# A change to a kernel

A Trainium2 kernel in Tile for eight cores. Each change is traced through the code before it is run; then its result is given, and at the end why.

## The inputs

From the reference program:

~~~python
kernel_name = 'mk_seq_preln_d1_jaxref_r8_37118f'
~~~

The reference program's inputs, by name, type and shape, before any split over the cores:

~~~text
L0_attn_x: bfloat16 [8, 512, 128]
L0_attn_w_q: bfloat16 [128, 1024]
L0_attn_w_kv: bfloat16 [128, 2048]
L0_attn_w_out: bfloat16 [1024, 128]
L0_attn_b_out: bfloat16 [128]
L0_attn_sort_w: bfloat16 [1, 12, 128, 64]
L0_ffn_attn_nw: bfloat16 [128]
L0_ffn_attn_nb: bfloat16 [128]
L0_ffn_wg: bfloat16 [128, 8]
L0_ffn_inter_w: bfloat16 [8, 128, 512]
L0_ffn_inter_b: bfloat16 [8, 512]
L0_ffn_output_w: bfloat16 [8, 512, 128]
L0_ffn_output_b: bfloat16 [8, 128]
L0_ffn_res_inter_w: bfloat16 [128, 512]
L0_ffn_res_inter_b: bfloat16 [512]
L0_ffn_res_output_w: bfloat16 [512, 128]
L0_ffn_res_output_b: bfloat16 [128]
L0_ffn_res_coef: bfloat16 [128, 2]
~~~

## The kernel

This version passes the check below.

~~~python
import numpy as np
import ml_dtypes
from concourse import bass, mybir
DT = mybir.dt
ACT = mybir.ActivationFunctionType
ALU = mybir.AluOpType
AX = mybir.AxisListType
ENG = mybir.EngineType
NEG = -30000.0
ORDER = ((0, 0), (1, 0), (2, 0), (0, 1), (1, 1), (2, 1), (3, 0), (3, 1))
def input_shard_spec():
    return {"L0_attn_x": (("core_a", "core_b", "hbm"), None, None)}
def _consts():
    p = np.arange(128)
    ident = np.eye(128, dtype=np.float32)
    c = np.arange(64)
    u = (p % 32) // 8
    mask_s = np.where(((c[None, :] % 32) // 8) == u[:, None], 0.0, NEG)
    cb = c // 8
    d = cb[None, :] - u[:, None]
    mid = (d >= 0) & (d <= 2) & (c[None, :] < 48)
    first = mid & ~((p[:, None] < 32) & (c[None, :] < 8))
    last = mid & ~((p[:, None] >= 96) & (c[None, :] >= 40))
    ml = [np.where(m, 0.0, NEG) for m in (first, mid, last)]
    tri = (p[:, None] < p[None, :]).astype(np.float32)
    bf = ml_dtypes.bfloat16
    c1 = np.concatenate([ident.astype(bf).view(np.uint16), ident.astype(np.float16).view(np.uint16)], axis=1).view(bf)
    b16 = np.concatenate([-ident, mask_s] + ml + [tri, np.ones((128, 128)), -np.ones((128, 128))], axis=1).astype(bf)
    sel = np.zeros((128, 8, 128), np.float32)
    for e in range(8):
        sel[32 * (e % 4) + e, e, :] = 1.0
    bind = (p[:, None] // 8 == np.arange(16)[None, :]).astype(np.float32)
    rev = np.broadcast_to(8.0 - np.arange(8), (128, 8))
    f32 = np.concatenate([bind, rev, -np.ones((128, 128)), ident], axis=1)
    before = (np.arange(8)[None, :] < np.arange(8)[:, None]).astype(np.float32)
    return c1, b16, sel.reshape(128, 1024).astype(bf), f32.astype(np.float32), before.astype(np.float32)
def kernel(tc, ins, outs):
    nc = tc.nc
    F32, F16, BF = DT.float32, DT.float16, DT.bfloat16
    out = outs[0]
    c1_np, b16_np, sel_np, f32_np, before_np = _consts()
    c1_d = nc.inline_tensor(c1_np, name="c_c1")
    b16_d = nc.inline_tensor(b16_np, name="c_b16")
    sel_d = nc.inline_tensor(sel_np, name="c_sel")
    f32_d = nc.inline_tensor(f32_np, name="c_f32")
    bef_d = nc.inline_tensor(before_np, name="c_bef")
    pid = nc.sync.partition_id()
    with (
        tc.sbuf_pool(name="w", bufs=1) as W,
        tc.sbuf_pool(name="k", bufs=3) as K3,
        tc.psum_pool(name="ps", bufs=4) as PS,
        tc.psum_pool(name="pq", bufs=2) as PQ,
        tc.manual_schedule(engines={ENG.PE, ENG.Activation, ENG.DVE}),
    ):
        mm, act, V = nc.tensor.matmul, nc.scalar.activation, nc.vector
        def psum(shape=(128, 512), dtype=F32):
            return PS.tile(list(shape), dtype, tag="ps", name="ps")
        def pair():
            return PQ.tile([128, 2, 512], F32, tag="pq", name="pq")
        zz = W.tile([128, 512], BF, name="zz")
        V.memset(zz[:], 0.0)
        def warm(dst, n):
            for _ in range(n):
                mm(dst, zz[:, 0:128], zz[:, 0:dst.shape[1]], start=True, stop=True, skip_group_check=True)
        warm(pair()[:, 0], 8)
        x_sb = W.tile([128, 4, 128], BF, name="x_sb")
        nc.sync.dma_start(x_sb[:], ins["L0_attn_x"][0].rearrange("(t p) d -> p t d", p=128))
        c1 = W.tile([128, 256], BF, name="c1")
        nc.scalar.dma_start(c1[:], c1_d[:, :])
        wq = W.tile([128, 1024], BF, name="wq")
        nc.sync.dma_start(wq[:], ins["L0_attn_w_q"][:, :])
        wk = W.tile([128, 1024], BF, name="wk")
        nc.scalar.dma_start(wk[:], ins["L0_attn_w_kv"][:, 0:1024])
        cf = W.tile([128, f32_np.shape[1]], F32, name="cf")
        nc.sync.dma_start(cf[:], f32_d[:, :])
        nc.scalar.preload_act_table_set("natural_log_exp_and_others")
        sw = W.tile([128, 2, 6, 64], BF, name="sw")
        sw_src = ins["L0_attn_sort_w"][0].rearrange("(q h) (s e) v -> h e s q v", h=2, s=2)
        for s in range(2):
            for h2 in range(2):
                nc.sync.dma_start(sw[h2 * 64:(h2 + 1) * 64, s], sw_src[h2, :, s])
        cb = W.tile([128, b16_np.shape[1]], BF, name="cb")
        nc.sync.dma_start(cb[:], b16_d[:, :])
        wv = W.tile([128, 1024], BF, name="wv")
        nc.sync.dma_start(wv[:], ins["L0_attn_w_kv"][:, 1024:2048])
        wo = W.tile([128, 8, 128], BF, name="wo")
        nc.sync.dma_start(wo[:], ins["L0_attn_w_out"].rearrange("(c p) d -> p c d", p=128))
        wgb = W.tile([128, 10], BF, name="wgb")
        nwb = W.tile([128, 2], BF, name="nwb")
        rbi = W.tile([128, 4], BF, name="rbi")
        bob = W.tile([128, 128], BF, name="bob")
        x32 = W.tile([128, 4, 128], F32, name="x32")
        epsb = W.tile([128, 2], F32, name="epsb")
        nc.gpsimd.memset(epsb[:, 0:1], 1e-5)
        nc.gpsimd.memset(epsb[:, 1:2], 1e-17)
        nc.gpsimd.tensor_copy(x32[:], x_sb[:])
        nc.gpsimd.dma_start(bob[:], ins["L0_attn_b_out"][:].partition_broadcast(128))
        nc.gpsimd.dma_start(wgb[:, 0:8], ins["L0_ffn_wg"][:, :])
        nc.gpsimd.dma_start(wgb[:, 8:10], ins["L0_ffn_res_coef"][:, :])
        nc.gpsimd.dma_start(nwb[:, 0:1], ins["L0_ffn_attn_nw"][:].unsqueeze(1))
        nc.gpsimd.dma_start(nwb[:, 1:2], ins["L0_ffn_attn_nb"][:].unsqueeze(1))
        nc.gpsimd.dma_start(rbi[:], ins["L0_ffn_res_inter_b"].rearrange("(c p) -> p c", p=128))
        bef = W.tile([1, 8], F32, name="bef")
        nc.sync.dma_start(bef[:], bef_d[bass.ds(pid, 1), :])
        wr1 = W.tile([128, 512], BF, name="wr1")
        nc.sync.dma_start(wr1[:], ins["L0_ffn_res_inter_w"][:, :])
        selt = W.tile([128, 8, 128], BF, name="selt")
        nc.sync.dma_start(selt[:], sel_d[:, :].rearrange("p (e m) -> p e m", e=8))
        w1 = W.tile([128, 8, 512], BF, name="w1")
        nc.sync.dma_start(w1[:], ins["L0_ffn_inter_w"].rearrange("e m i -> m e i"))
        b1 = W.tile([128, 512], BF, name="b1")
        b2 = W.tile([128, 128], BF, name="b2")
        w2 = W.tile([128, 4, 8, 128], BF, name="w2")
        w2_src = ins["L0_ffn_output_w"].rearrange("e (c p) d -> p c e d", p=128)
        for c in range(4):
            nc.sync.dma_start(w2[:, c], w2_src[:, c])
        wr2 = W.tile([128, 4, 128], BF, name="wr2")
        nc.sync.dma_start(wr2[:], ins["L0_ffn_res_output_w"].rearrange("(c p) d -> p c d", p=128))
        ident = c1[:, 0:128]
        i16 = c1[:, 128:256].bitcast(F16)
        negid = cb[:, 0:128]
        mask_s = cb[:, 128:192]
        mask_l = [cb[:, 192 + 64 * i:256 + 64 * i] for i in range(3)]
        tri = cb[:, 384:512]
        ones16 = cb[:, 512:640]
        neg16 = cb[:, 640:768]
        bind = cf[:, 0:16]
        rev = cf[:, 16:24]
        neg1 = cf[:, 24:152]
        id32 = cf[:, 152:280]
        XA = W.tile([128, 13312], F16, name="XA")
        xnT = XA[:, 0:544]
        nc.gpsimd.memset(xnT[:, 0:8], 0.0)
        nc.gpsimd.memset(xnT[:, 520:544], 0.0)
        nc.gpsimd.memset(b1[:], 0.0)
        nc.gpsimd.memset(b2[:], 0.0)
        nc.sync.dma_start(b1[0:8], ins["L0_ffn_inter_b"][:, :])
        nc.sync.dma_start(b2[0:8], ins["L0_ffn_output_b"][:, :])
        nc.sync.dma_start(b2[8:9], ins["L0_ffn_res_output_b"][:].unsqueeze(0))
        fT = W.tile([128, 512], BF, name="fT")
        nc.gpsimd.memset(fT[:], 0.0)
        ohb = W.tile([128, 4, 128], BF, name="ohb")
        nc.gpsimd.memset(ohb[:], 0.0)
        nwf = W.tile([128, 2], F32, name="nwf")
        nc.gpsimd.tensor_copy(nwf[:], nwb[:])
        wg32 = W.tile([128, 10], F32, name="wg32")
        nc.gpsimd.tensor_copy(wg32[:], wgb[:])
        rbf = W.tile([128, 4], F32, name="rbf")
        nc.gpsimd.tensor_copy(rbf[:], rbi[:])
        xb32 = W.tile([128, 4, 128], F32, name="xb32")
        nc.gpsimd.tensor_tensor(xb32[:], x32[:], bob[:].unsqueeze(1).broadcast_to([128, 4, 128]), ALU.add)
        st = W.tile([128, 4, 6], F32, name="st")
        mv = W.tile([128, 4, 2], F32, name="mv")
        lnv = W.tile([128, 4], F32, name="lnv")
        rs = W.tile([128, 4], F32, name="rs")
        mr = W.tile([128, 4], F32, name="mr")
        rm2 = W.tile([128, 2, 4], F32, name="rm2")
        rhl = W.tile([128, 2, 2, 4], BF, name="rhl")
        brs = W.tile([128, 4, 4, 16], BF, name="brs")
        xn16 = W.tile([128, 4, 128], F16, name="xn16")
        for t in range(4):
            V.bn_stats(st[:, t], x_sb[:, t])
        for t in range(4):
            V.bn_aggr(mv[:, t], st[:, t])
        act(lnv[:], mv[:, :, 1], ACT.Ln, bias=epsb[:, 0:1])
        act(rs[:], lnv[:], ACT.Exp, scale=-0.5)
        V.tensor_tensor(rm2[:, 1], mv[:, :, 0], rs[:], ALU.mult)
        V.tensor_scalar(xn16[:, 0], x_sb[:, 0], mv[:, 0, 0:1], rs[:, 0:1], ALU.subtract, ALU.mult)
        V.tensor_copy(rm2[:, 0], rs[:])
        V.tensor_scalar(xn16[:, 1], x_sb[:, 1], mv[:, 1, 0:1], rs[:, 1:2], ALU.subtract, ALU.mult)
        V.tensor_copy(rhl[:, 0], rm2[:])
        V.tensor_scalar(xn16[:, 2], x_sb[:, 2], mv[:, 2, 0:1], rs[:, 2:3], ALU.subtract, ALU.mult)
        V.tensor_tensor(rhl[:, 1], rm2[:], rhl[:, 0], ALU.subtract)
        V.tensor_scalar(xn16[:, 3], x_sb[:, 3], mv[:, 3, 0:1], rs[:, 3:4], ALU.subtract, ALU.mult)
        V.tensor_tensor(brs[:], bind.unsqueeze(1).unsqueeze(1).broadcast_to([128, 4, 4, 16]),
                        rhl[:].rearrange("p a k t -> p (a k) t").unsqueeze(3).broadcast_to([128, 4, 4, 16]), ALU.mult)
        wqT = W.tile([128, 8, 128], BF, name="wqT")
        wkT = W.tile([128, 8, 128], BF, name="wkT")
        ptq = psum((128, 8, 128), BF)
        for j in range(8):
            nc.tensor.transpose(ptq[:, j], wq[:, j * 128:(j + 1) * 128], ident)
        nc.scalar.copy(wqT[:], ptq[:])
        ptk = psum((128, 8, 128), BF)
        for j in range(8):
            nc.tensor.transpose(ptk[:, j], wk[:, j * 128:(j + 1) * 128], ident)
        V.tensor_copy(wkT[:], ptk[:])
        ptx = psum((128, 512), F16)
        for t in range(4):
            nc.tensor.transpose(ptx[:, t * 128:(t + 1) * 128], xn16[:, t], i16)
        V.tensor_copy(xnT[:, 8:520], ptx[:])
        xTp = W.tile([128, 8, 64], F16, name="xTp")
        nc.scalar.copy(xTp[:], ptx[:].rearrange("p (v t) -> p t v", t=8))
        xbT = W.tile([128, 64], F32, name="xbT")
        pxb = psum()
        for hl in range(2):
            for t in range(4):
                mm(pxb[:, t * 16:(t + 1) * 16], x_sb[:, t], brs[:, 2 * hl, t], start=(hl == 0 and t == 0), stop=False, skip_group_check=True)
        for hl in range(2):
            mm(pxb[:, 0:64], neg16, brs[:, 2 * hl + 1].rearrange("p t b -> p (t b)"), start=False, stop=(hl == 1), skip_group_check=True)
        V.tensor_copy(xbT[:], pxb[:, 0:64])
        B32 = W.tile([128, 2, 6, 64], F32, name="B32")
        pb = [psum(), psum()]
        for q in range(6):
            for side, wT in ((0, wqT), (1, wkT)):
                for h2 in range(2):
                    rows = slice(h2 * 64, h2 * 64 + 64)
                    mm(pb[h2][:, q * 64:(q + 1) * 64], wT[rows, q + 2], sw[rows, side, q], start=(side == 0), stop=(side == 1), skip_group_check=True, tile_position=(h2 * 64, 0))
        for h2 in range(2):
            (V.tensor_copy if h2 else nc.scalar.copy)(B32[:, h2], pb[h2][:, 0:384].rearrange("p (q v) -> p q v", q=6))
        A = W.tile([128, 16, 128], F16, name="A")
        Aq = A[:, :].rearrange("p (q h) d -> p q h d", h=2)
        def emit_A(g, evs, mid=None):
            pa = [psum(), psum()]
            for j in range(4):
                for h2 in range(2):
                    rows = slice(h2 * 64, h2 * 64 + 64)
                    mm(pa[h2][:, j * 128:(j + 1) * 128], wqT[rows, 4 * g + j], wkT[rows, 4 * g + j], start=True, stop=True,
                       skip_group_check=True, tile_position=(h2 * 64, 0))
            for h2 in range(2):
                if h2 and mid:
                    mid()
                evs[h2](Aq[:, 4 * g:4 * g + 4, h2], pa[h2][:].rearrange("p (j d) -> p j d", j=4))
        emit_A(0, (nc.scalar.copy, nc.scalar.copy))
        xnP = W.tile([128, 4, 128], F16, name="xnP")
        ptp = psum((128, 4, 128), F16)
        for m in range(4):
            nc.tensor.transpose(ptp[:, m], xTp[:, 2 * m:2 * m + 2].rearrange("p t v -> p (t v)"), i16)
        nc.scalar.copy(xnP[:], ptp[:])
        pr = psum()
        for h2 in range(2):
            mm(pr[h2 * 64:h2 * 64 + 64, 0:384], xbT[:], B32[:, h2].rearrange("p q v -> p (q v)"), start=True, stop=True)
        prv = pr[:, 0:384].rearrange("p (q v) -> p q v", q=6)
        rm = [W.tile([128, 3], F32, name=f"rm{k}") for k in range(2)]
        rx = [W.tile([128, 3, 64], F32, name=f"rx{k}") for k in range(2)]
        rr = [W.tile([128, 3], F32, name=f"rr{k}") for k in range(2)]
        R16 = [W.tile([128, 3, 64], F16, name=f"R16{k}") for k in range(2)]
        RT = [W.tile([128, 3, 128], F16, name=f"RT{k}") for k in range(2)]
        G = W.tile([128, 16, 512], F16, name="G")
        def emit_G(k, on_v):
            pg = pair()
            for j in range(2):
                mm(pg[:, j], A[:, 2 * k + j], xnT[:, 8:520], start=True, stop=True)
            sc = 1.0 if k < 2 else 0.125
            if on_v is None:
                act(G[:, 2 * k], pg[:, 0], ACT.Copy, scale=sc)
                V.tensor_scalar(G[:, 2 * k + 1], pg[:, 1], sc, None, ALU.mult)
            elif on_v:
                V.tensor_scalar(G[:, 2 * k:2 * k + 2], pg[:], sc, None, ALU.mult)
            else:
                act(G[:, 2 * k:2 * k + 2], pg[:], ACT.Copy, scale=sc)
        Xv = XA[:, 544:544 + 6144].rearrange("p (h u t) -> p t h u", h=12, t=8)
        def emit_Xr(half, m):
            px = [psum(), psum()]
            for t2 in range(2):
                rows = slice(t2 * 64, t2 * 64 + 64)
                mm(px[t2][:, 0:384], xnP[rows, m], RT[half][rows].rearrange("p q u -> p (q u)"), start=True, stop=True, tile_position=(t2 * 64, 0))
            for t2 in range(2):
                (V.tensor_copy if t2 else nc.scalar.copy)(Xv[:, 2 * m + t2, half * 6:half * 6 + 6], px[t2][:, 0:384].rearrange("p (h u) -> p h u", h=6))
        def emit_RT(k):
            ptr = psum((128, 3, 128), F16)
            for q in range(3):
                for t2 in range(2):
                    nc.tensor.transpose(ptr[t2 * 64:t2 * 64 + 64, q], R16[k][:, q], i16)
            V.tensor_copy(RT[k][:], ptr[:])
        XT = W.tile([128, 4, 12, 128], F16, name="XT")
        def emit_XT(t, k, ev):
            pt = psum((128, 6, 128), F16)
            for j in range(6):
                o = 544 + (6 * k + j) * 512 + t * 128
                nc.tensor.transpose(pt[:, j], XA[:, o:o + 128], i16)
            ev(XT[:, t, 6 * k:6 * k + 6], pt[:])
        xs = W.tile([128, 2, 4, 128], F16, name="xs")
        def emit_xs():
            for s in range(2):
                pt = psum((128, 4, 128), F16)
                for t in range(4):
                    o = 32 * s + t * 128
                    nc.tensor.transpose(pt[:, t], xnT[:, o:o + 128], i16)
                V.tensor_copy(xs[:, s], pt[:])
        wvT = W.tile([128, 8, 128], BF, name="wvT")
        VO = W.tile([128, 16, 128], F16, name="VO")
        VOq = VO[:, :].rearrange("p (q h) d -> p q h d", h=2)
        def emit_wvT():
            pt = psum((128, 8, 128), BF)
            for j in range(8):
                nc.tensor.transpose(pt[:, j], wv[:, j * 128:(j + 1) * 128], ident)
            V.tensor_copy(wvT[:], pt[:])
        def emit_VO(g):
            pa = psum()
            h2, lo = g % 2, (g // 2) * 4
            rows = slice(h2 * 64, h2 * 64 + 64)
            for j in range(4):
                mm(pa[:, j * 128:(j + 1) * 128], wvT[rows, lo + j], wo[rows, lo + j], start=True, stop=True, skip_group_check=True)
            act(VOq[:, lo:lo + 4, h2], pa[:].rearrange("p (j d) -> p j d", j=4), ACT.Copy, scale=64.0)
        pk = [prv[:, 3 * k:3 * k + 3] for k in range(2)]
        def emit_R1(k):
            V.tensor_reduce(rm[k][:], pk[k], AX.X, ALU.max)
            V.tensor_scalar(rm[k][:], rm[k][:], 0.0, None, ALU.max)
            V.scalar_tensor_tensor(rx[k][:], pk[k], 0.0, rm[k][:].unsqueeze(2).broadcast_to([128, 3, 64]), ALU.max, ALU.subtract)
            act(rx[k][:], rx[k][:], ACT.Exp)
        def emit_R2(k):
            emit_R2a(k)
            emit_R2b(k)
        def emit_R2a(k):
            V.tensor_reduce(rr[k][:], rx[k][:], AX.X, ALU.add)
        def emit_R2b(k):
            V.reciprocal(rr[k][:], rr[k][:])
            V.tensor_tensor(R16[k][:], rx[k][:], rr[k][:].unsqueeze(2).broadcast_to([128, 3, 64]), ALU.mult)
        emit_R1(0)
        emit_G(0, False)
        emit_R1(1)
        emit_R2(0)
        emit_G(1, False)
        emit_RT(0)
        emit_Xr(0, 0)
        emit_Xr(0, 1)
        emit_G(2, False)
        emit_Xr(0, 2)
        emit_Xr(0, 3)
        emit_G(3, True)
        emit_A(1, (nc.scalar.copy, nc.scalar.copy))
        x1 = W.tile([128, 4, 128], F32, name="x1")
        psv, Ps, PTs, mxs, o16s, oTs = {}, {}, {}, {}, {}, {}
        pov = {}
        GRP = ((0, 6), (6, 11), (11, 16))
        def emit_S(i):
            t, half = ORDER[i]
            ps = psum()
            pv = ps[:].rearrange("p (h j) -> p h j", h=8)
            psv[i] = pv
            if half == 0:
                ml = mask_l[0 if t == 0 else 2 if t == 3 else 1]
                mm(pv[:, 0:4], ident, ml.unsqueeze(1).broadcast_to([128, 4, 64]), start=True, stop=False, skip_group_check=True)
                mm(pv[:, 4:8], ident, mask_s.unsqueeze(1).broadcast_to([128, 4, 64]), start=False, stop=False, skip_group_check=True)
            else:
                mm(pv, ident, mask_s.unsqueeze(1).broadcast_to([128, 8, 64]), start=True, stop=False, skip_group_check=True)
            for hh in range(8):
                h = half * 8 + hh
                for b in range(4):
                    rows = slice(b * 32, b * 32 + 32)
                    tok = t * 128 + b * 32
                    gl = G[:, h, tok:tok + 32]
                    if h < 4:
                        mm(pv[rows, hh, 0:48], gl, xnT[:, tok:tok + 48], start=False, stop=False, skip_group_check=True)
                    else:
                        d = 536 + (h - 4) * 512
                        keys = XA[:, 8 + tok:8 + tok + 2 * d].rearrange("p (s c) -> p s c", s=2)[:, :, 0:32]
                        mm(pv[rows, hh].rearrange("p (s c) -> p s c", s=2), gl, keys, start=False, stop=False, skip_group_check=True)
        def emit_M(i):
            mxs[i] = K3.tile([128, 8], BF, name="mx")
            V.tensor_reduce(mxs[i][:], psv[i], AX.X, ALU.max)
        def emit_XE(i):
            mm(psv[i], negid, mxs[i][:].unsqueeze(2).broadcast_to([128, 8, 64]), start=False, stop=True, skip_group_check=True)
            Ps[i] = K3.tile([128, 8, 64], F16, name="P")
            act(Ps[i][:], psv[i], ACT.Exp)
        Pn = {}
        sms = {}
        def emit_SUMa(i):
            sm = sms[i] = K3.tile([128, 2, 8], F32, name="sm")
            V.tensor_reduce(sm[:, 0], Ps[i][:], AX.X, ALU.add)
            if i == 7:
                emit_G2(0)
            V.reciprocal(sm[:, 1], sm[:, 0])
        def emit_SUMb(i):
            Pn[i] = K3.tile([128, 8, 64], F16, name="Pn")
            (V if i == 7 else nc.gpsimd).tensor_tensor(Pn[i][:], Ps[i][:], sms[i][:, 1].unsqueeze(2).broadcast_to([128, 8, 64]), ALU.mult)
        def emit_T(i):
            t, half = ORDER[i]
            if half == 0:
                PTs[t] = W.tile([128, 16, 2, 32], F16, name=f"PT{t}")
            V.transpose(PTs[t][:, half * 8:half * 8 + 8].rearrange("p h s q -> p (h s q)"), Pn[i][:].rearrange("p h j -> p (h j)"))
        def emit_AVm(i):
            t, half = ORDER[i]
            PT = PTs[t]
            if i in (5, 7):
                bk = [psum() for _ in range(4)]
            else:
                avs = [pair(), pair()]
                bk = [avs[b // 2][:, b % 2] for b in range(4)]
            B4 = [(b, slice(b * 32, b * 32 + 32)) for b in range(4)]
            def o(b, h0, h1):
                return bk[b][:, h0 * 32:h1 * 32].rearrange("p (h q) -> p h q", q=32)
            if half == 0:
                for s in range(2):
                    for b, rows in B4:
                        mm(o(b, 0, 4), xs[rows, s, t], PT[rows, 0:4, s], start=(s == 0), stop=False, skip_group_check=True, tile_position=(b * 32, 0))
            lo = 4 if half == 0 else 0
            for b, rows in B4:
                mm(o(b, lo, 8), xn16[rows, t], PT[rows, half * 8 + lo:half * 8 + 8, 0], start=(half == 1), stop=False, skip_group_check=True, tile_position=(b * 32, 0))
            for hh in range(lo, 8):
                h = half * 8 + hh
                for b, rows in B4:
                    mm(o(b, hh, hh + 1), XT[rows, t, h - 4], PT[rows, h:h + 1, 1], start=False, stop=(hh == 7), skip_group_check=True, tile_position=(b * 32, 0))
            avt[i] = bk if i in (5, 7) else avs
        avt = {}
        def emit_AVe(i, k, ev):
            t, half = ORDER[i]
            if half == 0 and k == 0:
                oTs[t] = W.tile([128, 16, 4, 32], F16, name=f"oT{t}")
            if i in (5, 7):
                for b in (2 * k, 2 * k + 1) if i == 5 else (k,):
                    ev(oTs[t][:, half * 8:half * 8 + 8, b], avt[i][b][:, 0:256].rearrange("p (h q) -> p h q", q=32))
                return
            dst = oTs[t][:, half * 8:half * 8 + 8, 2 * k:2 * k + 2].rearrange("p h b q -> p b h q")
            src = avt[i][k][:, :, 0:256].rearrange("p b (h q) -> p b h q", q=32)
            ev(dst, src)
        st2 = W.tile([128, 4, 6], F32, name="st2")
        mv2 = W.tile([128, 4, 2], F32, name="mv2")
        l2 = W.tile([128, 4, 2], F32, name="l2")
        rsz = W.tile([128, 4, 2], F32, name="rsz")
        z = W.tile([128, 4, 128], F32, name="z")
        a32 = W.tile([128, 512], F32, name="a32")
        a16 = W.tile([128, 512], BF, name="a16")
        base = W.tile([128, 4, 128], F32, name="base")
        bs = W.tile([128, 4, 2], F32, name="bs")
        lg = W.tile([128, 4, 10], F32, name="lg")
        pws = {}
        def emit_W(t, half):
            if half == 0:
                pws[t] = avt[2 * t + 2][1][:, 1, 256:384] if t in (1, 2) else psum()[:, 0:128]
            for h in range(half * 8, half * 8 + 8):
                mm(pws[t], oTs[t][:, h].rearrange("p b q -> p (b q)"), VO[:, h], start=(h == 0 and t not in (1, 2)), stop=(h == 15), skip_group_check=True)
        def emit_X1(t):
            V.scalar_tensor_tensor(x1[:, t], pws[t], 1.0 / 64.0, xb32[:, t], ALU.mult, ALU.add)
        def emit_B2(t):
            V.bn_stats(st2[:, t], x1[:, t])
        def emit_G2(t):
            V.bn_aggr(mv2[:, t], st2[:, t])
        def emit_L1(t):
            act(l2[:, t, 1:2], mv2[:, t, 1:2], ACT.Ln, bias=epsb[:, 1:2])
            act(rsz[:, t, 1:2], l2[:, t, 1:2], ACT.Exp, scale=-0.5)
        def emit_Z(t, eng):
            eng.tensor_scalar(z[:, t], x1[:, t], mv2[:, t, 0:1], rsz[:, t, 1:2], ALU.subtract, ALU.mult)
        def emit_rs1():
            act(l2[:, :, 0], mv2[:, :, 1], ACT.Ln, bias=epsb[:, 0:1])
            act(rsz[:, :, 0], l2[:, :, 0], ACT.Exp, scale=-0.5)
            nc.gpsimd.tensor_tensor(bs[:, :, 1], rsz[:, :, 0], mv2[:, :, 0], ALU.mult)
            nc.gpsimd.tensor_scalar(bs[:, :, 0], rsz[:, :, 0], 1.0, None, ALU.add)
        def emit_base():
            for t in range(4):
                nc.gpsimd.tensor_scalar(base[:, t], x1[:, t], bs[:, t, 0:1], bs[:, t, 1:2], ALU.mult, ALU.subtract)
        pzs = {}
        def emit_ZT(t):
            cols = slice(t * 128, t * 128 + 128)
            if t not in pzs:
                pzs[t] = avt[6][0][:, 1 - t, 256:512] if t < 2 else psum()[:, 0:256]
            pz = pzs[t]
            if t < 2:
                mm(pz[:, 0:128], z[:, t], id32, start=False, stop=True, is_transpose=True, skip_group_check=True)
            else:
                nc.tensor.transpose(pz[:, 0:128], z[:, t], id32)
            act(a32[:, cols], pz[:, 0:128], ACT.Identity, scale=nwf[:, 0:1], bias=nwf[:, 1:2])
            nc.gpsimd.tensor_copy(a16[:, cols], a32[:, cols])
        def emit_LG(t):
            pl = pzs[t]
            mm(pl[:, 128:138], a32[:, t * 128:(t + 1) * 128], wg32[:], start=(t > 1), stop=True, skip_group_check=True)
            nc.scalar.copy(lg[:, t], pl[:, 128:138])
        SC, VC = nc.scalar.copy, V.tensor_copy
        emit_S(0)
        emit_S(1)
        emit_R2a(1)
        emit_M(0)
        emit_R2b(1)
        emit_XE(0)
        emit_G(4, False)
        emit_M(1)
        emit_RT(1)
        emit_XE(1)
        emit_G(5, False)
        emit_SUMa(0)
        emit_SUMb(0)
        emit_Xr(1, 0)
        emit_S(2)
        emit_Xr(1, 1)
        emit_M(2)
        emit_XE(2)
        emit_G(6, False)
        emit_SUMa(1)
        emit_SUMb(1)
        emit_Xr(1, 2)
        emit_xs()
        emit_XT(0, 0, SC)
        emit_T(0)
        emit_G(7, False)
        emit_Xr(1, 3)
        emit_wvT()
        EXTRA = {3: ((emit_XT, 1, 0, SC), (emit_VO, 0)),
                 4: ((emit_XT, 2, 0, VC), (emit_VO, 1)),
                 5: ((emit_XT, 0, 1, SC), (emit_VO, 2)),
                 6: ((emit_XT, 1, 1, VC), (emit_VO, 3)),
                 7: ((emit_XT, 2, 1, VC), (emit_XT, 3, 0, SC), (emit_XT, 3, 1, VC))}
        for i in range(3, 8):
            emit_S(i)
            emit_M(i)
            if i > 3:
                emit_XE(i - 1)
            emit_SUMa(i - 1)
            emit_SUMb(i - 1)
            emit_T(i - 2)
            emit_AVm(i - 3)
            if i == 7:
                emit_XE(7)
            for k in range(2):
                emit_AVe(i - 3, k, SC)
            if i == 7:
                emit_W(0, 0)
                emit_W(0, 1)
                emit_X1(0)
                emit_B2(0)
            for f, *a in EXTRA[i]:
                f(*a)
        m8 = W.tile([128, 4], F32, name="m8")
        m2 = W.tile([128, 4], F32, name="m2")
        s8 = W.tile([128, 4], F32, name="s8")
        s2 = W.tile([128, 4], F32, name="s2")
        r8 = W.tile([128, 4], F32, name="r8")
        ex = W.tile([128, 4, 10], F32, name="ex")
        oh = W.tile([128, 4, 8], F32, name="oh")
        f9 = W.tile([128, 4, 9], F32, name="f9")
        g1 = W.tile([128, 4], F32, name="g1")
        ohT = W.tile([128, 512], BF, name="ohT")
        ae = W.tile([128, 8, 512], BF, name="ae")
        g = W.tile([128, 4, 512], BF, name="g")
        rg = W.tile([128, 4, 512], BF, name="rg")
        ohv = ohb[:].rearrange("p t (r c) -> p t r c", c=32)
        def bc(a, n):
            return a.unsqueeze(2).broadcast_to([128, a.shape[1], n])
        def gate_a(lo, hi, part=None):
            n = hi - lo
            sl = slice(lo, hi)
            if part in (None, 0):
                V.tensor_reduce(m8[:, sl], lg[:, sl, 0:8], AX.X, ALU.max)
            if part in (None, 1):
                V.tensor_tensor(oh[:, sl], lg[:, sl, 0:8], bc(m8[:, sl], 8), ALU.is_equal)
            if part in (None, 2):
                V.tensor_tensor(oh[:, sl], oh[:, sl], rev.unsqueeze(1).broadcast_to([128, n, 8]), ALU.mult)
        def gate_b(lo, hi):
            sl = slice(lo, hi)
            V.tensor_reduce(s8[:, sl], oh[:, sl], AX.X, ALU.max)
        def gate_c(lo, hi):
            n = hi - lo
            sl = slice(lo, hi)
            V.tensor_tensor(ohv[:, sl, :, 0:8], oh[:, sl].unsqueeze(2).broadcast_to([128, n, 4, 8]),
                            s8[:, sl].unsqueeze(2).unsqueeze(3).broadcast_to([128, n, 4, 8]), ALU.is_equal)
        def gate_d(lo, hi):
            pt = psum((128, 512), BF)
            for t in range(lo, hi):
                nc.tensor.transpose(pt[:, t * 128:(t + 1) * 128], ohb[:, t], ident)
            V.tensor_copy(ohT[:, lo * 128:hi * 128], pt[:, lo * 128:hi * 128])
        L = {}
        S2 = {}
        def sel(k, jj):
            cols = slice(k * 256, k * 256 + 256)
            for j in range(2 * jj, 2 * jj + 2):
                S2[k, j] = psum()
            for j in range(2 * jj, 2 * jj + 2):
                rows = slice(j * 32, j * 32 + 32)
                for r in range(2):
                    mm(S2[k, j][:, r * 256:(r + 1) * 256], selt[rows, r * 4 + j], ohT[rows, cols], start=(r == 0), stop=True,
                       tile_position=(j * 32, 0), skip_group_check=True)
        def ae_ev(k, j):
            cols = slice(k * 256, k * 256 + 256)
            aej = ae[:].rearrange("p (r j) c -> p j r c", j=4)[:, j, :, cols]
            V.tensor_tensor(aej, S2[k, j][:].rearrange("p (r c) -> p r c", r=2),
                            a16[:, cols].unsqueeze(1).broadcast_to([128, 2, 256]), ALU.mult)
        def l1_dst(k, c):
            return L[k][:, c // 2, (c % 2) * 256:(c % 2) * 256 + 256]
        def l1_bias(k, cs=range(4)):
            for c in cs:
                mm(l1_dst(k, c), b1[:, c * 128:(c + 1) * 128], ohT[:, k * 256:k * 256 + 256], start=(c % 2 == 0), stop=False, skip_group_check=True)
        def l1(k, j, cs=range(4)):
            for c in cs:
                for e in (j, j + 4):
                    mm(l1_dst(k, c), w1[:, e, c * 128:(c + 1) * 128], ae[:, e, k * 256:k * 256 + 256], start=False, stop=(e == 7), skip_group_check=True)
        def gelu(k):
            for m in range(2):
                act(g[:, 2 * m:2 * m + 2, k * 256:k * 256 + 256], L[k][:, m].rearrange("p (c n) -> p c n", c=2), ACT.Gelu_apprx_tanh)
        q1 = {}
        def r1(c):
            q1[c] = psum()
            mm(q1[c][:], wr1[:, c * 128:(c + 1) * 128], a16[:], start=True, stop=True)
        def r1g(c):
            act(rg[:, c], q1[c][:], ACT.Gelu_apprx_tanh, bias=rbf[:, c:c + 1])
        emit_SUMa(7)
        emit_L1(0)
        emit_Z(0, nc.gpsimd)
        emit_T(6)
        emit_SUMb(7)
        emit_AVm(5)
        emit_W(1, 0)
        emit_W(1, 1)
        emit_AVe(5, 0, nc.scalar.copy)
        emit_AVe(5, 1, nc.scalar.copy)
        emit_X1(1)
        emit_T(7)
        emit_B2(1)
        emit_G2(1)
        emit_AVm(6)
        emit_ZT(0)
        emit_L1(1)
        emit_W(2, 0)
        emit_AVm(7)
        emit_AVe(6, 0, nc.scalar.copy)
        emit_Z(1, V)
        emit_ZT(1)
        emit_AVe(6, 1, V.tensor_copy)
        emit_LG(0)
        emit_LG(1)
        emit_W(2, 1)
        emit_AVe(7, 0, nc.scalar.copy)
        emit_AVe(7, 2, V.tensor_copy)
        emit_AVe(7, 1, nc.scalar.copy)
        gate_a(0, 2, 0)
        emit_AVe(7, 3, V.tensor_copy)
        emit_W(3, 0)
        emit_W(3, 1)
        gate_a(0, 2, 1)
        emit_X1(2)
        gate_a(0, 2, 2)
        emit_B2(2)
        gate_b(0, 2)
        emit_G2(2)
        emit_L1(2)
        emit_Z(2, nc.gpsimd)
        gate_c(0, 2)
        emit_X1(3)
        for k in range(2):
            L[k] = pair()
        gate_d(0, 2)
        pzs[2] = psum()[:, 0:256]
        warm(L[1][:, 1, 0:256], 1)
        emit_B2(3)
        sel(0, 0)
        emit_G2(3)
        emit_L1(3)
        emit_ZT(2)
        ae_ev(0, 0)
        l1_bias(0)
        emit_LG(2)
        emit_Z(3, V)
        emit_ZT(3)
        ae_ev(0, 1)
        l1(0, 0, (0, 1))
        emit_LG(3)
        sel(0, 1)
        l1(0, 0, (2, 3))
        gate_a(2, 4)
        nc.gpsimd.tensor_tensor(ex[:, :, 0:8], lg[:, :, 0:8], bc(m8[:], 8), ALU.subtract)
        gate_b(2, 4)
        gate_c(2, 4)
        ae_ev(0, 2)
        nc.gpsimd.tensor_copy(oh[:], ohb[:, :, 0:8])
        l1(0, 1)
        gate_d(2, 4)
        V.tensor_tensor(m2[:], lg[:, :, 8], lg[:, :, 9], ALU.max)
        nc.gpsimd.tensor_tensor(ex[:, :, 8:10], lg[:, :, 8:10], bc(m2[:], 2), ALU.subtract)
        emit_rs1()
        act(ex[:], ex[:], ACT.Exp)
        ae_ev(0, 3)
        sel(1, 0)
        ae_ev(1, 0)
        l1(0, 2)
        pc = psum()
        for t in range(4):
            mm(pc[:, 0:8], ones16, ohb[:, t, 0:8], start=(t == 0), stop=(t == 3))
        cnt = W.tile([1, 8], F32, name="cnt")
        nc.scalar.copy(cnt[:], pc[0:1, 0:8])
        ae_ev(1, 1)
        l1(0, 3)
        sel(1, 1)
        gelu(0)
        emit_base()
        ae_ev(1, 2)
        ae_ev(1, 3)
        l1_bias(1)
        plc = psum()
        lv = plc[:, 0:32].rearrange("p (t e) -> p t e", e=8)
        first = True
        for t in range(4):
            for s in range(t):
                mm(lv[:, t], ones16, ohb[:, s, 0:8], start=first, stop=False, skip_group_check=True)
                first = False
            mm(lv[:, t], tri, ohb[:, t, 0:8], start=first, stop=True, skip_group_check=True)
            first = False
        lvs = W.tile([128, 4, 8], F32, name="lvs")
        nc.scalar.copy(lvs[:], lv)
        l1(1, 0)
        r1(0)
        r1(1)
        r1g(0)
        r1g(1)
        l1(1, 1)
        allc = W.tile([1, 8, 8], F32, name="allc")
        with tc.collective(replica_groups=[list(range(8))], shared_outs=[allc[:]], sems=1) as cc:
            (recv,) = cc.sems
            inc = cc.remote_dma_broadcast_einops(allc[:], cnt[:], remote_sem=recv, repeat="R p f -> S p R f")
            cc.wait_inc(recv, inc, acquire=[allc[:]])
        V.tensor_reduce(s8[:], ex[:, :, 0:8], AX.X, ALU.add)
        V.tensor_reduce(s2[:], ex[:, :, 8:10], AX.X, ALU.add)
        V.reciprocal(r8[:], s8[:])
        V.reciprocal(s2[:], s2[:])
        V.tensor_tensor(f9[:, :, 8], ex[:, :, 8], s2[:], ALU.mult)
        V.tensor_tensor(g1[:], ex[:, :, 9], s2[:], ALU.mult)
        V.tensor_tensor(g1[:], g1[:], r8[:], ALU.mult)
        am = W.tile([1, 8, 8], F32, name="am")
        off = W.tile([1, 8], F32, name="off")
        V.tensor_tensor(am[:], allc[:], bef[:].unsqueeze(2).broadcast_to([1, 8, 8]), ALU.mult)
        V.tensor_reduce(off[:], am[:].rearrange("p r e -> p e r"), AX.X, ALU.add, negate=True)
        l1(1, 2)
        r1(2)
        r1(3)
        r1g(2)
        r1g(3)
        poff = psum()
        mm(poff[:, 0:8], neg1[0:1, :], off[:], start=True, stop=True)
        l1(1, 3)
        gelu(1)
        loc = W.tile([128, 4, 8], F32, name="loc")
        V.tensor_tensor(loc[:], lvs[:], poff[:, 0:8].unsqueeze(1).broadcast_to([128, 4, 8]), ALU.add)
        V.tensor_tensor(loc[:], loc[:], oh[:], ALU.mult)
        V.tensor_reduce(s2[:], loc[:], AX.X, ALU.add)
        V.scalar_tensor_tensor(g1[:], s2[:], 511.5, g1[:], ALU.is_lt, ALU.mult)
        V.tensor_tensor(f9[:, :, 0:8], oh[:], bc(g1[:], 8), ALU.mult)
        py, p2 = {}, {}
        def y(t, mid=None):
            tok = slice(t * 128, t * 128 + 128)
            if t < 3:
                yp = pair()
                py[t] = [yp[:, 0], yp[:, 1], yp]
                order = [(c, eh) for c in range(4) for eh in range(2)]
            else:
                py[t] = [psum()[:], psum()[:]]
                order = [(c, eh) for eh in range(2) for c in range(4)]
            for k, (c, eh) in enumerate(order):
                if k == 6 and mid is not None:
                    mid()
                mm(py[t][eh], g[:, c, tok], w2[:, c, eh * 4:eh * 4 + 4].rearrange("p e d -> p (e d)"), start=(c == 0), stop=(c == 3))
        ym, y2 = {}, {}
        def yr(t):
            tok = slice(t * 128, t * 128 + 128)
            p2[t] = psum()
            for c in range(4):
                mm(p2[t][:, 0:128], rg[:, c, tok], wr2[:, c], start=(c == 0), stop=(c == 3))
            ym[t] = K3.tile([128, 9, 128], BF, name="ym")
            act(ym[t][:, 8], p2[t][:, 0:128], ACT.Copy, scale=f9[:, t, 8:9])
        def yev(t):
            y2[t] = K3.tile([128, 4, 128], BF, name="y2")
            if t < 3:
                V.tensor_tensor(ym[t][:, 0:8], py[t][2][:].rearrange("p k (e d) -> p (k e) d", e=4),
                                f9[:, t, 0:8].unsqueeze(2).broadcast_to([128, 8, 128]), ALU.mult)
                V.tensor_tensor(y2[t][:], ym[t][:, 0:4], ym[t][:, 4:8], ALU.add)
            else:
                for eh in range(2):
                    V.tensor_tensor(ym[t][:, eh * 4:eh * 4 + 4], py[t][eh].rearrange("p (e d) -> p e d", e=4),
                                    f9[:, t, eh * 4:eh * 4 + 4].unsqueeze(2).broadcast_to([128, 4, 128]), ALU.mult)
        fin = [W.tile([128, 128], BF, name=f"fin{t}") for t in range(4)]
        every = [W.tile([128, 8, 128], BF, name=f"every{t}") for t in range(4)]
        def yfin(t):
            tok = slice(t * 128, t * 128 + 128)
            pfin = psum()
            mm(pfin[:, 0:128], fT[:, tok], b2[:], start=True, stop=False)
            mm(pfin[:, 0:128], ident, ym[t][:, 8], start=False, stop=False)
            src = [y2[t][:, e] for e in range(4)] if t < 3 else [ym[t][:, e] for e in range(8)]
            for e, a in enumerate(src):
                mm(pfin[:, 0:128], ident, a, start=False, stop=(e == len(src) - 1))
            return V.tensor_tensor(fin[t][:], pfin[:, 0:128], base[:, t], ALU.add)
        with tc.collective(replica_groups=[list(range(8))], shared_outs=[e[:] for e in every], sems=4) as cc:
            def cast(t):
                inc = cc.remote_dma_broadcast_einops(every[t][:], fin[t][:], remote_sem=cc.sems[t], repeat="R p f -> S p R f")
                cc.wait_inc(cc.sems[t], inc, acquire=[every[t][:]])
            def store(t, after=None):
                st = nc.sync.dma_start(out.rearrange("r (t p) d -> t p r d", p=128)[t], every[t][:])
                if after is not None:
                    tc.add_manual_dep(st.ins, after.ins.name, mybir.DependencyInfo(mybir.DependencyClass.Sync, mybir.DependencyReason.DATA),
                                      reason="store behind the last broadcast")
            def send(t):
                cast(t)
                store(t)
            yr(0)
            y(0)
            pf = psum()
            for t in range(4):
                nc.tensor.transpose(pf[0:9, t * 128:(t + 1) * 128], f9[:, t], id32)
            nc.scalar.copy(fT[0:9, :], pf[0:9, :])
            yev(0)
            yr(1)
            y(1, lambda: yfin(0))
            send(0)
            yev(1)
            yr(2)
            y(2, lambda: yfin(1))
            send(1)
            yev(2)
            yr(3)
            y(3, lambda: yfin(2))
            cast(2)
            yev(3)
            last = yfin(3)
            store(2, last)
            send(3)
~~~

## The check

Each version is built for the chip and then run in the instruction-level simulator with its race detector on. The run must end, and the outputs must be finite and agree with the reference within bounds. A version can fail by a data race, a semaphore race, a deadlock, NaN or inf, wrong values, a read of memory that it has not written, or a refusal by the build. The simulator fills memory that was never written with NaN and refuses most reads of bytes that still belong to an earlier tile. Tile gives a tile its slot at its first write; tiles of one tag take their slots in the order in which the code first writes them, while other ready work may be reordered; a deadlock over slots is found when the kernel is built. The race detector takes semaphore waits and drains, with what follows from them, as order. Queue order serves between TensorE's matmuls and transposes, except in the row-tile case below; on another engine it does not order a compute instruction's write after an earlier compute instruction's read, whatever the distance. It also counts as data races, when nothing orders them, two engines on one PSUM bank and 32-partition quadrant, reads included; two matmuls from different row tiles of one tiling mode into one bank and quadrant; and two Pool instructions in which different Q7 cores both read or both write the same 16 partitions, the cores being counted from each operand's start partition. A wait on an engine's compute instruction covers its earlier compute instructions. Most reads of SBUF or PSUM bytes last written under another tensor's name are refused, padding included.

## Change 1, to the kernel above

~~~diff
--- before.py
+++ after.py
@@ -359,7 +359,7 @@
             sm = sms[i] = K3.tile([128, 2, 8], F32, name="sm")
             V.tensor_reduce(sm[:, 0], Ps[i][:], AX.X, ALU.add)
             if i == 7:
-                emit_G2(0)
+                emit_X1(1)
             V.reciprocal(sm[:, 1], sm[:, 0])
         def emit_SUMb(i):
             Pn[i] = K3.tile([128, 8, 64], F16, name="Pn")
@@ -426,9 +426,9 @@
             V.bn_stats(st2[:, t], x1[:, t])
         def emit_G2(t):
             V.bn_aggr(mv2[:, t], st2[:, t])
-        def emit_L1(t):
-            act(l2[:, t, 1:2], mv2[:, t, 1:2], ACT.Ln, bias=epsb[:, 1:2])
-            act(rsz[:, t, 1:2], l2[:, t, 1:2], ACT.Exp, scale=-0.5)
+        def emit_L1(t, n=1):
+            act(l2[:, t:t + n, 1], mv2[:, t:t + n, 1], ACT.Ln, bias=epsb[:, 1:2])
+            act(rsz[:, t:t + n, 1], l2[:, t:t + n, 1], ACT.Exp, scale=-0.5)
         def emit_Z(t, eng):
             eng.tensor_scalar(z[:, t], x1[:, t], mv2[:, t, 0:1], rsz[:, t, 1:2], ALU.subtract, ALU.mult)
         def emit_rs1():
@@ -440,41 +440,49 @@
             for t in range(4):
                 nc.gpsimd.tensor_scalar(base[:, t], x1[:, t], bs[:, t, 0:1], bs[:, t, 1:2], ALU.mult, ALU.subtract)
         pzs = {}
+        def emit_ZT01():
+            pz = pzs[0] = avt[6][0][:, :, 256:512]
+            for t in range(2):
+                mm(pz[:, t, 0:128], z[:, t], id32, start=False, stop=True, is_transpose=True, skip_group_check=True)
+            act(a32[:, 0:256].rearrange("p (t c) -> p t c", t=2), pz[:, :, 0:128], ACT.Identity, scale=nwf[:, 0:1], bias=nwf[:, 1:2])
+            nc.gpsimd.tensor_copy(a16[:, 0:256], a32[:, 0:256])
+        def emit_LG01():
+            pl = pzs[0]
+            for t in range(2):
+                mm(pl[:, t, 128:138], a32[:, t * 128:(t + 1) * 128], wg32[:], start=False, stop=True, skip_group_check=True)
+            nc.scalar.copy(lg[:, 0:2], pl[:, :, 128:138])
         def emit_ZT(t):
             cols = slice(t * 128, t * 128 + 128)
             if t not in pzs:
-                pzs[t] = avt[6][0][:, 1 - t, 256:512] if t < 2 else psum()[:, 0:256]
+                pzs[t] = psum()[:, 0:256]
             pz = pzs[t]
-            if t < 2:
-                mm(pz[:, 0:128], z[:, t], id32, start=False, stop=True, is_transpose=True, skip_group_check=True)
-            else:
-                nc.tensor.transpose(pz[:, 0:128], z[:, t], id32)
+            nc.tensor.transpose(pz[:, 0:128], z[:, t], id32)
             act(a32[:, cols], pz[:, 0:128], ACT.Identity, scale=nwf[:, 0:1], bias=nwf[:, 1:2])
             nc.gpsimd.tensor_copy(a16[:, cols], a32[:, cols])
         def emit_LG(t):
             pl = pzs[t]
-            mm(pl[:, 128:138], a32[:, t * 128:(t + 1) * 128], wg32[:], start=(t > 1), stop=True, skip_group_check=True)
+            mm(pl[:, 128:138], a32[:, t * 128:(t + 1) * 128], wg32[:], start=True, stop=True, skip_group_check=True)
             nc.scalar.copy(lg[:, t], pl[:, 128:138])
         SC, VC = nc.scalar.copy, V.tensor_copy
         emit_S(0)
+        emit_G(4, False)
         emit_S(1)
         emit_R2a(1)
         emit_M(0)
         emit_R2b(1)
         emit_XE(0)
-        emit_G(4, False)
         emit_M(1)
         emit_RT(1)
+        emit_G(5, False)
         emit_XE(1)
-        emit_G(5, False)
         emit_SUMa(0)
         emit_SUMb(0)
         emit_Xr(1, 0)
         emit_S(2)
+        emit_M(2)
+        emit_G(6, False)
         emit_Xr(1, 1)
-        emit_M(2)
         emit_XE(2)
-        emit_G(6, False)
         emit_SUMa(1)
         emit_SUMb(1)
         emit_Xr(1, 2)
@@ -488,7 +496,7 @@
                  4: ((emit_XT, 2, 0, VC), (emit_VO, 1)),
                  5: ((emit_XT, 0, 1, SC), (emit_VO, 2)),
                  6: ((emit_XT, 1, 1, VC), (emit_VO, 3)),
-                 7: ((emit_XT, 2, 1, VC), (emit_XT, 3, 0, SC), (emit_XT, 3, 1, VC))}
+                 7: ((emit_XT, 2, 1, VC), (emit_XT, 3, 0, SC))}
         for i in range(3, 8):
             emit_S(i)
             emit_M(i)
@@ -505,8 +513,6 @@
             if i == 7:
                 emit_W(0, 0)
                 emit_W(0, 1)
-                emit_X1(0)
-                emit_B2(0)
             for f, *a in EXTRA[i]:
                 f(*a)
         m8 = W.tile([128, 4], F32, name="m8")
@@ -581,32 +587,32 @@
             mm(q1[c][:], wr1[:, c * 128:(c + 1) * 128], a16[:], start=True, stop=True)
         def r1g(c):
             act(rg[:, c], q1[c][:], ACT.Gelu_apprx_tanh, bias=rbf[:, c:c + 1])
-        emit_SUMa(7)
-        emit_L1(0)
-        emit_Z(0, nc.gpsimd)
-        emit_T(6)
-        emit_SUMb(7)
         emit_AVm(5)
         emit_W(1, 0)
         emit_W(1, 1)
         emit_AVe(5, 0, nc.scalar.copy)
         emit_AVe(5, 1, nc.scalar.copy)
-        emit_X1(1)
+        emit_XT(3, 1, SC)
+        emit_X1(0)
+        emit_B2(0)
+        emit_SUMa(7)
+        emit_G2(0)
+        emit_T(6)
+        emit_B2(1)
+        emit_SUMb(7)
+        emit_G2(1)
+        emit_L1(0, 2)
+        emit_Z(0, nc.gpsimd)
         emit_T(7)
-        emit_B2(1)
-        emit_G2(1)
+        emit_Z(1, V)
         emit_AVm(6)
-        emit_ZT(0)
-        emit_L1(1)
+        emit_AVe(6, 0, nc.scalar.copy)
+        emit_AVe(6, 1, V.tensor_copy)
         emit_W(2, 0)
         emit_AVm(7)
-        emit_AVe(6, 0, nc.scalar.copy)
-        emit_Z(1, V)
-        emit_ZT(1)
-        emit_AVe(6, 1, V.tensor_copy)
-        emit_LG(0)
-        emit_LG(1)
+        emit_ZT01()
         emit_W(2, 1)
+        emit_LG01()
         emit_AVe(7, 0, nc.scalar.copy)
         emit_AVe(7, 2, V.tensor_copy)
         emit_AVe(7, 1, nc.scalar.copy)
~~~

### Trace

1. The hunks, in order.
- `emit_SUMa`: for i = 7 the inner call becomes `emit_X1(1)` in place of `emit_G2(0)`; it touches `pws[1]`, `x1[:, 1]`.
- `emit_L1(t, n=1)`: slices become `[:, t:t + n, 1]` on `l2`, `mv2`, `rsz`.
- New `emit_ZT01` and `emit_LG01`: both banks of `avt[6][0]`, cols 256:384 and 384:394; `a32`, `a16`, `lg[:, 0:2]`. `emit_ZT` and `emit_LG` keep only the t ≥ 2 form.
- Early phase: `emit_G(4)`, `emit_G(5)`, `emit_G(6)` and `emit_M(2)` move earlier (tag `pq`, tag `ps`, `G`).
- `EXTRA[7]` loses `(emit_XT, 3, 1, VC)`; `emit_X1(0)`, `emit_B2(0)` leave the loop.
- Tail: AVm(5) to LG01 is reordered; `emit_XT(3, 1, SC)` is issued there.

2. `emit_X1(1)` inside `emit_SUMa(7)`: is `pws[1]` set and written by then? The tail runs `emit_AVm(5)`, `emit_W(1, 0)`, `emit_W(1, 1)`, and only later `emit_SUMa(7)`. `pws[1]` is `avt[4][1][:, 1, 256:384]`, set in `emit_W(1, 0)`. Its matmuls have start False; AVm(4) has half = 1, and its `start=(half == 1)` matmul cleared that bank's bits, with only cols 0:256 written since. So h = 0 overwrites and h = 1..15 add, and h = 15 precedes X1(1). The two `oTs[1]` halves come from AVe(1) and AVe(4), both in the loop.

3. Statistics chain. DVE order: X1(0), B2(0), reduce of `Ps[7]`, X1(1), reciprocal, G2(0), T(6), B2(1), SUMb(7), G2(1), T(7), Z(1). `mv2[:, 0]` and `mv2[:, 1]` are both written before `emit_L1(0, 2)`. Its operands are [128, 2] at element step 2, fp32 in SBUF, which ScalarE takes. For `emit_L1(2)` and `emit_L1(3)` the slice is [128, 1]. Z reads `rsz[:, t, 1:2]`, which is the same column. Ln and Exp use the loaded set as before. No read precedes its writer.

4. Early phase, tag `pq`. G(4) needs `A[8]`, `A[9]`, written by `emit_A(1, ...)` earlier. Each `emit_G` takes one pair and its own evacuation frees it; two slots serve G(3), G(4), G(5), G(6) in rotation. On ACT, G(4) now precedes XE(0) and G(5) precedes XE(1); neither depends on those exps. S(0), S(1), S(2) read only `G` heads 0 to 7, from G(0) to G(3), so moving G(4) to G(6) changes no data.

5. Early phase, tag `ps`, four slots. S(0), S(1) take two; RT(1) a third; XE(0) frees S(0). Xr(1,0) takes two and both evacuations are emitted with it; S(2) one; Xr(1,1) two. At the widest point S(2), Xr(1,1) and one remaining Xr(1,0) tile are live, and that last one drains on its own copies. M(2) now sits before the Xr(1,1) copy on DVE and needs only S(2) from PE, already queued. No cycle.

6. Tag `ps` in the tail: does holding `pws[0]` longer block AVm(5)? At the end of i = 7 the recent `ps` tiles are `psv[7]`, `pws[0]`, XT(2,1), XT(3,0). AVm(5) asks for four, so its last slot must wait for X1(0), which the code writes after AVm(5). X1(0) is on DVE. DVE work ahead of it is M(7), SUMa(6)'s reduce and reciprocal, T(5) and the XT(2,1) copy; none needs AVm(5). X1(0) itself needs W(0,1), ahead of AVm(5) on PE, and `xb32` from Pool. ACT frees `psv[7]` by XE(7) and XT(3,0) by its copy, both ahead of AVe(5). So PE waits for DVE, DVE waits for earlier PE work, and nothing closes a loop. This is a wait that the old order did not have; it closes because a tile gets its slot at its first write and each engine advances on its own.

7. Next slots: XT(3,1) takes one after AVe(5,0) and AVe(5,1) free AVm(5)'s four. AVm(7) takes four, needing AVe(5) and the XT(3,1) copy, all earlier on ACT. XT row 3 is read in AVm(6) at indices 0 to 3 (from XT(3,0)) and in AVm(7) at 4 to 11 (4, 5 from XT(3,0), 6 to 11 from XT(3,1)), and XT(3,1) comes first. AVm(5) uses row 2 only, from XT(2,0) and XT(2,1).

8. Tag `pq` in the tail: AVm(6) takes both pairs, so both of AVm(4)'s must be free. Their accessors are AVe(4, k), W(1) and X1(1). X1(1) waits behind the reduce of `Ps[7]`, which needs XE(7) on ACT, ahead of AVe(4). It is free. Later `L[0]`, `L[1]` need `avt[6]` free: AVe(6), LG01's copy, X1(2), all emitted before `warm(L[1]...)`.

9. Cross-engine cycle in the tail? ACT: AVe(5), XT(3,1), L1(0,2), AVe(6,0), ZT01, LG01, AVe(7). DVE ends Z(1), AVe(6,1). PE: AVm(6), W(2,0), AVm(7), ZT01, W(2,1), LG01. L1 needs G2(1) on DVE; Z(1) needs L1; AVe(6,1) needs AVm(6), which needs T(6); AVm(7) needs T(7), ahead of Z(1). ZT01 needs Z(0) on Pool and Z(1). Every arrow points backwards.

10. `emit_ZT01` accumulation bits. AVm(6) has half = 0; per bank b one matmul with `start=(s == 0)` clears the 2 KiB bank in all four quadrants (the Trainium skill, PSUM page). The writes that follow cover cols 0:256. The transposes at 256:384 therefore overwrite, t = 0 in bank 0 and t = 1 in bank 1, and LG01 at 384:394 overwrites too with start False. W(2) lies in `avt[6][1]`, another pair. No start True lands between.

11. Bank sharing: AVe(6,0) on ACT reads both banks of `avt[6][0]` before the PE transposes; the ZT01 activation then reads them before LG01 writes. Does anything order these? They are accesses to one tile, and Tile serializes same-bank pairs of two engines. AVe(6,1) on DVE, W(2,0) on PE and X1(2) share `avt[6][1]` in the same way. AVm row tiles b each keep their own bank; slot reuse between AVm(5) and AVm(7) has an evacuation between.

12. Shapes: `a32[:, 0:256]` as (2, 128) matches `pz[:, :, 0:128]`; `lg[:, 0:2]` is [128, 2, 10] against `pl[:, :, 128:138]`. Reading two banks in one instruction is what AVe already does. `a16[:, 0:256]` is written on Pool from SBUF, legal. `pzs[2]` is set before ZT(2); `pzs[3]` in ZT(3). No call to `emit_ZT(0)`, `emit_ZT(1)`, `emit_LG(0)` or `emit_LG(1)` remains, so the dropped start False branch is not missed.

13. K3 tags: `Pn[7]` on DVE needs T(4) done; `sm` for i = 7 needs SUMb(4). Both are in the loop. T(6) precedes SUMb(7) as before.

14. Weighing: no fault was reached. The riskiest new access is AVm(5) taking a fourth `ps` slot while `pws[0]` is unread; the line that closes it is `emit_X1(0)`, whose DVE predecessors and PE producer `emit_W(0, 1)` do not depend on AVm(5). The remaining doubt is a slot deadlock at build there. The forecast is a pass.

Verdict before the run: it passes the check (chance of passing: 83 in 100).

### Result

The version passed the check.

## Why change 1 passed

A near version deadlocked:

~~~text
concourse.bass_interp.DeadlockException: Deadlock detected!
Tile ps_1193 (needed by I-1194, InstMatmult from kernel.py::270) is waiting for a slot of tag 'ps' (without tag= or offset=, a tile's tag is its name) of pool 'ps' (bufs=4); all of that tag's slots are held by ps_1137, ps_1138, ps_1139, ps_1140.
If the tiles on a line above must be live at the same time, raise bufs= for their tag or give some of them another tag.
Core 0, ins I-1195, InstMatmult from kernel.py::270 deadlocked waiting for instruction I-1194, InstMatmult from kernel.py::270 to start in instruction I-1195
[cut]
~~~

From that version to this one:

~~~diff
--- before.py
+++ after.py
@@ -591,4 +591,6 @@
         emit_W(1, 0)
         emit_W(1, 1)
+        emit_AVe(5, 0, nc.scalar.copy)
+        emit_AVe(5, 1, nc.scalar.copy)
         emit_XT(3, 1, SC)
         emit_X1(0)
@@ -600,6 +602,4 @@
         emit_SUMb(7)
         emit_G2(1)
-        emit_AVe(5, 0, nc.scalar.copy)
-        emit_AVe(5, 1, nc.scalar.copy)
         emit_L1(0, 2)
         emit_Z(0, nc.gpsimd)
~~~

The tight place is `emit_XT(3, 1, SC)`, newly moved behind `emit_AVm(5)`. AVm(5) takes four `ps` tiles by `bk = [psum() for _ in range(4)]`, and tag `ps` has `bufs=4`, so the transposes of XT(3,1) can first write only after an evacuation frees one. Here `emit_AVe(5, 0, nc.scalar.copy)` and `emit_AVe(5, 1, nc.scalar.copy)` stand before it. The Activation queue therefore holds the AVe(5) copies ahead of XT's copy, and they need only AVm(5), earlier on PE.

The near version put those two lines after `emit_G2(1)`, behind XT on the same Activation queue, whose written order `tc.manual_schedule` keeps. XT's copy waited for its transposes, the transposes for a slot, and the slots for AVe(5) behind that copy. The message says this: ps_1193, needed by an InstMatmult, lacks a slot, all four being held by ps_1137 to ps_1140. By the line numbers in the diff, line 270 is the `nc.tensor.transpose` of `emit_XT`, and XT(3,1) is the only such call written after AVm(5), so ps_1193 is its tile. The numbers fit AVm(5) as the holder: 1141 to 1192 are 52 numbers, as many as AVm(5)'s 36 matmuls and the 16 of W(1, 0) and W(1, 1), which lie between the two.

The rule is the code's: four buffers, one in-order Activation queue, release after the last reader. In the starting kernel XT(3,1) was emitted before AVm(5), and its DVE copy did not sit on that queue.

On a chip. No chip run of this version is shown, and a pass in the simulator leaves that open.

The trace in hindsight. The forecast was right. Step 7 decided it: XT(3,1) gets its slot after AVe(5) frees AVm(5)'s four. Step 14 ranked another place as riskiest, AVm(5)'s fourth slot.

Step 6 is false in "This is a wait that the old order did not have": there the tiles before AVm(5) were `psv[7]`, `pws[0]`, XT(2,1), XT(3,0) and XT(3,1). AVm(5) takes all four slots, so it needed `pws[0]` released by `emit_X1(0)` there too; X1(0) was merely emitted earlier.

The pass settles the slot doubt in step 14. The near run shows it too: by the count above, AVm(5) had taken all four slots there.

To carry over. When a use of a PSUM tag moves behind a stage that takes all of its slots, check that the copies freeing those slots precede the moved tile's own copy on the in-order queue they share.
